# A change to a kernel

A Trainium2 kernel in Tile for eight cores. Each change is traced through the code before it is run; then its result is given, and at the end why.

## The inputs

From the reference program:

~~~python
kernel_name = 'mk_seq_postln_d2_jaxref_r8_c0657c'
~~~

The reference program's inputs, by name, type and shape, before any split over the cores:

~~~text
L0_attn_x: bfloat16 [4, 512, 256]
L0_attn_Wq: bfloat16 [256, 2048]
L0_attn_Wkv: bfloat16 [256, 1024]
L0_attn_Wo: bfloat16 [2048, 256]
L0_ffn_SU_ug: bfloat16 [256]
L0_ffn_SU_dp: bfloat16 [1024]
L0_ffn_Wscale_ug: bfloat16 [2048]
L0_ffn_Wscale_dp: bfloat16 [256]
L0_ffn_W_up: bfloat16 [1024, 256]
L0_ffn_W_gate: bfloat16 [1024, 256]
L0_ffn_W_down: bfloat16 [256, 1024]
L1_attn_w_attn: bfloat16 [256, 768]
L1_attn_w_proj: bfloat16 [256, 256]
L1_ffn_w_gate: bfloat16 [256, 8]
L1_ffn_w_gate_up: bfloat16 [8, 256, 256]
L1_ffn_w_down: bfloat16 [8, 128, 256]
L1_ffn_w_sh_gate_up: bfloat16 [256, 1024]
L1_ffn_w_sh_down: bfloat16 [512, 256]
~~~

## The kernel

This version passes the check below.

~~~python
from contextlib import ExitStack, nullcontext
import numpy as np
import ml_dtypes
import concourse.bass as bass
import concourse.tile as tile
from concourse import mybir
from concourse.kernels.custom_comms.operand import DstId, remote_transfer
from concourse.kernels.custom_comms.mesh import tile_mesh_allgather_device
from concourse.libnrt import (
    TRN2_NUM_CORES_PER_NODE,
    PhysicalAddress,
    get_dma_mask_from_physical,
    logical_to_physical_core_id,
)
F32 = mybir.dt.float32
BF16 = mybir.dt.bfloat16
AF = mybir.ActivationFunctionType
ALU = mybir.AluOpType
LOW, HIGH = 1e-15, 1e15
CHIP = [list(range(8))]
EIGHT = ("core_a", "core_b", "hbm")
def input_shard_spec():
    return {
        "L0_attn_x": (("core_a", "core_b"), None, None),
        "L0_ffn_W_up": (EIGHT, None),
        "L0_ffn_W_gate": (EIGHT, None),
        "L0_ffn_W_down": (EIGHT, None),
        "L0_ffn_Wscale_dp": (EIGHT,),
    }
NODE = TRN2_NUM_CORES_PER_NODE
def _pair_plan(node_id_4):
    phys = [logical_to_physical_core_id(lg, node_id_4, trn_type="TRN2") for lg in range(NODE)]
    plan = {}
    for lg, ps in enumerate(phys):
        pd = phys[lg ^ 1]
        free = get_dma_mask_from_physical(ps, pd)
        engines = [e for e in range(16) if free >> e & 1][:8]
        assert len(engines) == 8
        plan[ps] = (pd, sum(1 << e for e in engines))
    return plan
def _hadamard(n):
    h = np.ones((1, 1), np.float32)
    while h.shape[0] < n:
        h = np.block([[h, h], [h, -h]])
    return h
def _constants():
    eye = np.eye(128, dtype=np.float32)
    had = _hadamard(128)
    rot = np.zeros((128, 128), np.float32)
    for m in range(128):
        if m % 64 < 32:
            rot[m + 32, m] = -1.0
        else:
            rot[m - 32, m] = 1.0
    mats = np.concatenate([eye, rot, had, -had], axis=1)
    inv = 1.0 / 10000.0 ** (np.arange(0, 64, 2, dtype=np.float32) / np.float32(64))
    ang = np.arange(512, dtype=np.float32)[:, None] * inv[None, :].astype(np.float32)
    cos = np.concatenate([np.cos(ang)] * 4, axis=1).T
    sin = np.concatenate([np.sin(ang)] * 4, axis=1).T
    tab = np.zeros((2, 128, 2, 4, 2, 64), np.float32)
    for j in range(2):
        for o in range(2):
            for n, t in enumerate((cos, sin)):
                tab[j, :, n, :, o, :] = t[:, (j ^ o)::2].reshape(128, 4, 64)
    tab = tab.reshape(2, 128, 1024)
    i = np.arange(256)[:, None]
    k = np.arange(256)[None, :]
    full = np.zeros((2, 256, 4, 2, 64), bool)
    for j in range(2):
        full[j, :, :, 0] = (k <= i).reshape(256, 4, 64)
        full[j, :, :, 1] = ((k <= i) if j else (k < i)).reshape(256, 4, 64)
    full = full.reshape(2, 256, 512)
    hidden = 1.0 - full[:, 0:64, 0:128].astype(np.float32)
    p = np.arange(128)
    tri = [hidden[:, p % 64, :]] + [hidden[:, 32 * h + p % 32, :] for h in range(2)]
    eye64 = -1e30 * np.eye(64, dtype=np.float32)
    neg = [eye64[p % 64]] + [eye64[32 * h + p % 32] for h in range(2)]
    neg = np.broadcast_to(np.concatenate(neg, axis=1), (2, 128, 192))
    add = np.where(full, 0.0, -1e38).reshape(2, 2, 128, 512).transpose(0, 2, 1, 3)
    bf = ml_dtypes.bfloat16
    small = np.concatenate([tab] + tri + [neg], axis=2)
    return mats.astype(bf), small.astype(bf), np.ascontiguousarray(add).reshape(2, 128, 1024).astype(bf)
def kernel(tc, ins, outs):
    nc = tc.nc
    out = outs[0]
    V, S, G, T = nc.vector, nc.scalar, nc.gpsimd, nc.tensor
    pid = nc.partition_id()
    par = pid % 2
    other = (pid // 2) * 2 + 1 - par
    mats_np, small_np, add_np = _constants()
    mats_d = nc.inline_tensor(mats_np, name="c_mats")
    small_d = nc.inline_tensor(small_np, name="c_small")
    add_d = nc.inline_tensor(add_np, name="c_add")
    with (
        tc.tile_pool(name="const", bufs=1) as cp,
        tc.tile_pool(name="act", bufs=1) as ap,
        tc.tile_pool(name="work", bufs=2) as wp,
        tc.tile_pool(name="ps_s", bufs=2, space=bass.MemoryType.PSUM) as ps_s,
        tc.tile_pool(name="ps_a", bufs=2, space=bass.MemoryType.PSUM) as ps_a,
        tc.tile_pool(name="ps_b", bufs=2, space=bass.MemoryType.PSUM) as ps_b,
    ):
        banks = {"a": [ps_a], "b": [ps_b], "ab": [ps_a, ps_b]}
        stream = ["a", 0]
        def glued(first):
            return nullcontext() if first else tc.high_priority(offset=1000)
        def on(name):
            stream[0] = name
        stage = tc.tile_pool(name="stage", bufs=1)
        sp_ = stage.__enter__()
        def mtile(shape, dt=F32, name="mt"):
            pools = banks[stream[0]]
            stream[1] += 1
            return pools[stream[1] % len(pools)].tile(shape, dt, tag="m", name=name)
        def otile(shape, name="ot"):
            return mtile(shape, F32, name)
        def stile(shape, name="st"):
            full = ps_s.tile([128, 1024], F32, tag="s", name=name)
            return full[:, 0:512].rearrange("p (u n) -> p u n", u=2)
        zt = cp.tile([128, 512], BF16, name="zt")
        V.memset(zt[:], 0.0)
        warm = ps_s.tile([128, 1024], F32, tag="s", name="warm")
        for _ in range(9):
            T.matmul(warm[:, 0:512], zt[:, 0:128], zt[:], start=True, stop=True)
        mats = cp.tile([128, 512], BF16, name="mats")
        xall = cp.tile([128, 2, 2, 256], BF16, name="xall")
        xv = ins["L0_attn_x"][0].rearrange("(t p j) d -> p t j d", p=128, j=2)
        wkv = cp.tile([128, 2, 1024], BF16, name="wkv")
        wqr = sp_.tile([128, 2, 2048], BF16, name="wqr")
        wq = cp.tile([128, 2, 4, 4, 2, 64], BF16, name="wq")
        small = cp.tile([128, 1600], BF16, name="small")
        wkv_v = ins["L0_attn_Wkv"].rearrange("(k p) n -> p k n", p=128)
        wq_v = ins["L0_attn_Wq"].rearrange("(k p) n -> p k n", p=128)
        ld = nc.scalar.dma_start
        ld2 = nc.sync.dma_start
        ld(out=mats[:], in_=mats_d[:, :])
        ld(out=wkv[:, :, 0:512], in_=wkv_v[:, :, 0:512])
        ld(out=wqr[:, :, 0:512], in_=wq_v[:, :, 0:512])
        for t in range(2):
            for o in range(2):
                src = bass.ds(1 - par, 1) if o else bass.ds(par, 1)
                ld2(out=xall[:, o, t], in_=xv[:, t, src, :].rearrange("p j d -> p (j d)"))
            if t == 0:
                ld2(out=small[:], in_=small_d[bass.ds(par, 1)].rearrange("j p n -> p (j n)"))
        ld2(out=wkv[:, :, 512:1024], in_=wkv_v[:, :, 512:1024])
        for b in range(1, 4):
            ld2(out=wqr[:, :, 512 * b:512 * b + 512], in_=wq_v[:, :, 512 * b:512 * b + 512])
        tab = small[:, 0:1024].rearrange("p (c n) -> p c n", c=2)
        tri = small[:, 1024:1408].rearrange("p (v n) -> p v n", v=3)
        neg = small[:, 1408:1600].rearrange("p (v n) -> p v n", v=3)
        ident = mats[:, 0:128]
        rotm = mats[:, 128:256]
        had = mats[:, 256:384]
        nhad = mats[:, 384:512]
        wo = cp.tile([128, 16, 256], BF16, name="wo")
        wo_v = ins["L0_attn_Wo"].rearrange("(k p) n -> p k n", p=128)
        for b in range(2):
            ld2(out=wo[:, 8 * b:8 * b + 8], in_=wo_v[:, 8 * b:8 * b + 8])
        wud = cp.tile([128, 2, 256], BF16, name="wud")
        ld2(out=wud[:, 0], in_=ins["L0_ffn_W_up"][:, :])
        ld2(out=wud[:, 1], in_=ins["L0_ffn_W_gate"][:, :])
        wdn = cp.tile([32, 1024], BF16, name="wdn")
        ld2(out=wdn[:], in_=ins["L0_ffn_W_down"][:, :])
        sc_ug = cp.tile([128, 2], BF16, name="sc_ug")
        ld2(out=sc_ug[:], in_=ins["L0_ffn_Wscale_ug"].rearrange("(u c p) -> p u c", u=2, p=128)[:, :, bass.ds(pid, 1)].rearrange("p u c -> p (u c)"))
        sc_dp = cp.tile([32, 1], BF16, name="sc_dp")
        ld2(out=sc_dp[:], in_=ins["L0_ffn_Wscale_dp"].rearrange("(p u) -> p u", u=1))
        su_ug = cp.tile([128, 2], BF16, name="su_ug")
        ld2(out=su_ug[:], in_=ins["L0_ffn_SU_ug"].rearrange("(k p) -> p k", p=128))
        su_dp = cp.tile([128, 8], BF16, name="su_dp")
        ld2(out=su_dp[:], in_=ins["L0_ffn_SU_dp"].rearrange("(k p) -> p k", p=128))
        wa = cp.tile([128, 2, 768], BF16, name="wa")
        ld2(out=wa[:], in_=ins["L1_attn_w_attn"].rearrange("(k p) n -> p k n", p=128))
        wpj = cp.tile([128, 2, 256], BF16, name="wpj")
        ld2(out=wpj[:], in_=ins["L1_attn_w_proj"].rearrange("(k p) n -> p k n", p=128))
        wr = cp.tile([128, 2, 8], BF16, name="wr")
        ld2(out=wr[:], in_=ins["L1_ffn_w_gate"].rearrange("(k p) n -> p k n", p=128))
        wgu = cp.tile([128, 2, 8, 256], BF16, name="wgu")
        for k in range(2):
            ld2(out=wgu[:, k], in_=ins["L1_ffn_w_gate_up"][:, 128 * k:128 * k + 128, :].rearrange("e p n -> p e n"))
        wsg = cp.tile([128, 2, 1024], BF16, name="wsg")
        ld2(out=wsg[:], in_=ins["L1_ffn_w_sh_gate_up"].rearrange("(k p) n -> p k n", p=128))
        wd = cp.tile([128, 12, 256], BF16, name="wd")
        ld2(out=wd[:, 0:8], in_=ins["L1_ffn_w_down"].rearrange("e p n -> p e n"))
        ld2(out=wd[:, 8:12], in_=ins["L1_ffn_w_sh_down"].rearrange("(k p) n -> p k n", p=128))
        mhalf = cp.tile([128, 1], F32, name="mhalf")
        V.memset(mhalf[:], -0.5)
        ones = cp.tile([128, 1], F32, name="ones")
        V.memset(ones[:], 1.0)
        onesb = cp.tile([128, 1], BF16, name="onesb")
        V.memset(onesb[:], 1.0)
        PW = (256, 512)
        Pt = []
        for t in range(2):
            Pt.append([])
            for k in range(2):
                p_ = cp.tile([128, 8, PW[t]], BF16, name=f"P{t}{k}")
                z = PW[t] - 128
                G.memset(p_[:, :, z:z + 64], 0.0)
                Pt[t].append(p_)
        v0 = cp.tile([128, 4, 8, 65], BF16, name="v0")
        G.memset(v0[:, :, :, 64:65], 1.0)
        v1 = cp.tile([128, 4, 16, 17], BF16, name="v1")
        G.memset(v1[:, :, :, 16:17], 1.0)
        wkp = cp.tile([128, 2, 16, 32], BF16, name="wkp")
        wqp = cp.tile([128, 2, 16, 32], BF16, name="wqp")
        xT = ap.tile([128, 2, 4, 2, 64], BF16, name="xT")
        kr = ap.tile([128, 4, 512], BF16, name="kr")
        qr = ap.tile([128, 4, 4, 256], BF16, name="qr")
        rec = ap.tile([128, 96], F32, name="rec")
        rec0 = rec[:, 0:64].rearrange("p (t h) -> p t h", t=2)
        rec1 = rec[:, 64:96].rearrange("p (t h) -> p t h", t=2)
        oT = ap.tile([128, 2, 16, 128], BF16, name="oT")
        xb = [ap.tile([128, 2, 256], BF16, name=f"xb{n}") for n in range(4)]
        xl = [ap.tile([128, 2, 256], BF16, name=f"xl{n}") for n in range(2)]
        x1T = ap.tile([128, 2, 2, 128], BF16, name="x1T")
        x2s = ap.tile([128, 2, 2, 128], BF16, name="x2s")
        x3T = ap.tile([128, 2, 2, 128], BF16, name="x3T")
        x2g = [ap.tile([128, 256], BF16, name=f"x2g{t}") for t in range(2)]
        fin = [ap.tile([128, 8, 256], BF16, name=f"fin{t}") for t in range(2)]
        flags = ap.tile([128, 8, 2], BF16, name="flags")
        xo = ap.tile([128, 2, 256], BF16, name="xo")
        aT = ap.tile([128, 2, 8, 128], BF16, name="aT")
        actm = ap.tile([128, 2, 12, 128], BF16, name="actm")
        cmb = ap.tile([128, 2, 8], F32, name="cmb")
        q1 = ap.tile([128, 4, 256], BF16, name="q1")
        k1 = ap.tile([128, 4, 512], BF16, name="k1")
        o1 = ap.tile([128, 2, 256], BF16, name="o1")
        o1T = ap.tile([128, 2, 2, 128], BF16, name="o1T")
        def x_trans(t):
            for o in range(2):
                pt = mtile([128, 2, 128], BF16, "xTp")
                for k in range(2):
                    T.transpose(pt[:, k], xall[:, o, t, 128 * k:128 * k + 128], ident)
                V.tensor_copy(xT[:, :, 2 * t:2 * t + 2, o, :], pt[:].rearrange("p k (a n) -> p k a n", a=2))
        def rope(parts):
            raws, rots = [], []
            for (dst, src_ps, cos, sin, view, eng) in parts:
                raw = wp.tile([128, 512], BF16, tag="raw", name="raw")
                with tc.high_priority(offset=200):
                    S.copy(raw[:], src_ps[:])
                raws.append(raw)
                a = wp.tile([128, 512], BF16, tag="ra", name="ra")
                eng.tensor_tensor(view(a[:]), view(raw[:]), cos, ALU.mult)
                rots.append(a)
            for n, (dst, src_ps, cos, sin, view, eng) in enumerate(parts):
                rp = mtile([128, 512], F32, "rp")
                T.matmul(rp[:], rotm, raws[n][:], start=True, stop=True)
                b_ = wp.tile([128, 512], BF16, tag="rb", name="rb")
                V.tensor_tensor(view(b_[:]), view(rp[:]), sin, ALU.mult)
                done = V.tensor_tensor(dst, view(rots[n][:]), view(b_[:]), ALU.add)
            return done
        def k_part(t, b2, eng=None):
            kp = mtile([128, 512], F32, "kp")
            for bb in range(2):
                b = 2 * b2 + bb
                for k in range(2):
                    T.matmul(kp[:, 256 * bb:256 * bb + 256], wkv[:, k, 128 * b:128 * b + 128], xT[:, k, 2 * t:2 * t + 2].rearrange("p a o n -> p (a o n)"), start=k == 0, stop=k == 1)
            cs = [tab[:, c, 256 * t:256 * t + 256].unsqueeze(1).broadcast_to([128, 2, 256]) for c in range(2)]
            return (kr[:, 2 * b2:2 * b2 + 2, 256 * t:256 * t + 256], kp, cs[0], cs[1], lambda u: u.rearrange("p (b n) -> p b n", b=2), eng or V)
        def k_proj(t, b2):
            rope([k_part(t, b2)])
        def v_proj(a):
            vp = mtile([128, 512], F32, "vp")
            for k in range(2):
                T.matmul(vp[:], xT[:, k, a].rearrange("p o n -> p (o n)"), wkv[:, k, 512:1024], start=k == 0, stop=k == 1)
            S.copy(v0[:, a, :, 0:64], vp[:].rearrange("p (h d) -> p h d", h=8))
        def wq_order(b, eng):
            for k in range(2):
                eng.tensor_copy(wq[:, k, b].rearrange("p i r d -> p r i d"), wqr[:, k, 512 * b:512 * b + 512].rearrange("p (r i d) -> p r i d", r=2, i=4))
        tq = tab.rearrange("p c (a o n) -> p c a o n", a=4, o=2)[:, :, :, 0, :]
        def q_part(t, b, eng=None):
            qp = mtile([128, 512], F32, "qp")
            for i in range(4):
                for k in range(2):
                    T.matmul(qp[:, 128 * i:128 * i + 128], wq[:, k, b, i].rearrange("p r d -> p (r d)"), xT[:, k, 2 * t:2 * t + 2, 0, :], start=k == 0, stop=k == 1)
            cs = [tq[:, c, 2 * t:2 * t + 2, :].unsqueeze(1).broadcast_to([128, 4, 2, 64]) for c in range(2)]
            return (qr[:, b, :, 128 * t:128 * t + 128].rearrange("p i (a n) -> p i a n", a=2), qp, cs[0], cs[1], lambda u: u.rearrange("p (i a n) -> p i a n", i=4, a=2), eng or V)
        def q_proj(t, b):
            return rope([q_part(t, b)])
        UNITS = {0: [(0, 0, 128, 0, True), (1, 192, 64, 64, True)],
                 1: [(0, 0, 128, 128, False), (1, 128, 128, 128, False), (2, 256, 128, 128, True), (3, 448, 64, 192, True)]}
        def p_blocks(P, h, t):
            return [(a, P[:, h, 128 * a:128 * a + 128]) for a in range(2 if t == 0 else 4)]
        def score_units(P, t, mms, scale, variants, pos_of, units=None):
            for (a, off, w, q0, masked) in UNITS[t] if units is None else [UNITS[t][u] for u in units]:
                sp = ps_s.tile([128, 1024], F32, tag="s", name="sp")[:].rearrange("p (r n) -> p r n", r=2)
                so = [sp[:, r, 0:4 * w].rearrange("p (i n) -> p i n", i=4) for r in range(2)]
                if t and len(variants) == 2:
                    T.matmul(sp[:, 0, :], zt[:, 0:128], zt[:], start=True, stop=True)
                todo = [mms(r, a, slice(q0, q0 + w)) for r in range(2)]
                for n in range(len(todo[0])):
                    for r in range(2):
                        isl, kk, qq, pos = todo[r][n]
                        with glued(n + r == 0):
                            T.matmul(so[r][:, isl], kk, qq, start=n == 0, stop=not masked and n == len(todo[0]) - 1, tile_position=pos)
                if masked:
                    for v in variants:
                        for r in range(2):
                            p0 = pos_of(r)
                            rows = 64 if len(variants) == 1 else 32
                            with glued(False):
                              T.matmul(so[r][:, :, 0:64], tri[p0:p0 + rows, v], neg[p0:p0 + rows, v].unsqueeze(1).broadcast_to([rows, 4, 64]), start=False, stop=v == variants[-1], tile_position=(p0, 0))
                S.activation(P[:, :, off:off + w].rearrange("p (r i) n -> p r i n", r=2), sp[:, :, 0:4 * w].rearrange("p r (i n) -> p r i n", i=4), AF.Exp, scale=scale)
        osbs = {}
        def norm0(t, b, r, op):
            if r == 0:
                osbs[t, b] = wp.tile([128, 512], BF16, tag="osb", name="osb")
            osb = osbs[t, b]
            c0 = 8 * b + 4 * r
            V.reciprocal(rec0[:, t, c0:c0 + 4], op[:, :, 64])
            V.tensor_tensor(
                osb[:, 256 * r:256 * r + 256].rearrange("p (h d) -> p h d", h=4), op[:, :, 0:64],
                rec0[:, t, c0:c0 + 4].unsqueeze(2).broadcast_to([128, 4, 64]), ALU.mult)
        def attn0(t, b):
            P = Pt[t][b % 2]
            def mms(r, a, qs):
                h = slice(64 * r, 64 * r + 64)
                return [(slice(0, 4), kr[h, b, 128 * a:128 * a + 128], qr[h, b, :, qs], (64 * r, 0))]
            score_units(P, t, mms, 0.125, [0], lambda r: 64 * r)
        def av0(t, b):
            P = Pt[t][b % 2]
            for r in range(2):
                op = otile([128, 4, 65], "op")
                for i in range(4):
                    blks = p_blocks(P, 4 * r + i, t)
                    for n, (a, l) in enumerate(blks):
                        with glued(i + n == 0):
                            T.matmul(op[:, i], l, v0[:, a, 2 * b + r, :], start=n == 0, stop=n == len(blks) - 1)
                norm0(t, b, r, op)
        def o_trans(t, b):
            tp = mtile([128, 4, 128], BF16, "otp")
            for c in range(4):
                with glued(c == 0):
                    T.transpose(tp[:, c], osbs[t, b][:, 128 * c:128 * c + 128], ident)
            S.copy(oT[:, t, 4 * b:4 * b + 4, :], tp[:])
        def residual(ps, res, low=None):
            T.matmul(ps[:], ident, res, start=True, stop=False)
            if low is not None:
                T.matmul(ps[:], ident, low, start=False, stop=False)
        def layernorm(yy, dst, low=None):
            st = wp.tile([128, 6], F32, tag="st", name="st")
            mv = wp.tile([128, 2], F32, tag="mv", name="mv")
            rs = wp.tile([128, 1], F32, tag="rs", name="rs")
            V.bn_stats(st[:], yy)
            V.bn_aggr(mv[:], st[:])
            V.tensor_scalar(rs[:], mv[:, 1:2], 1e-5, None, ALU.add)
            G.tensor_tensor(rs[:], rs[:], mhalf[:], ALU.pow)
            V.tensor_scalar(dst, yy, mv[:, 0:1], rs[:, 0:1], ALU.subtract, ALU.mult)
            if low is not None:
                full = wp.tile([128, 256], F32, tag="full", name="full")
                V.tensor_scalar(full[:], yy, mv[:, 0:1], rs[:, 0:1], ALU.subtract, ALU.mult)
                G.tensor_tensor(low, full[:], dst, ALU.subtract)
        def to_T(src, dst, rhs=None, n=0):
            raw = mtile([128, 256], F32, "tT")
            for _ in range(n):
                T.matmul(raw[:], zt[:, 0:128], rhs, start=True, stop=True)
            pt = raw[:].bitcast(BF16)[:, 0:256].rearrange("p (k n) -> p k n", k=2)
            for k in range(2):
                T.transpose(pt[:, k], src[:, 128 * k:128 * k + 128], ident)
            V.tensor_copy(dst, pt)
        def wo_ln(t):
            aps = mtile([128, 256], F32, "aps")
            residual(aps, xall[:, 0, t])
            for c in range(16):
                T.matmul(aps[:], oT[:, t, c], wo[:, c], start=False, stop=c == 15)
            layernorm(aps[:], xb[0][:, t], xl[0][:, t])
            to_T(xb[0][:, t], x1T[:, t], oT[:, t, 14:16], 8 if t else 0)
        def glu(dst, gu):
            th = wp.tile([128, 256], F32, tag="th", name="th")
            S.activation(th[:], gu[:, 0], AF.Tanh, scale=0.5)
            m = wp.tile([128, 256], BF16, tag="gm", name="gm")
            V.scalar_tensor_tensor(m[:], th[:], 1.0, gu[:, 0], ALU.add, ALU.mult)
            V.scalar_tensor_tensor(dst, m[:], 0.5, gu[:, 1], ALU.mult, ALU.mult)
        def ffn0(t, gw):
            for c2 in range(4):
                gu = otile([128, 2, 256], "gu")
                for u in range(2):
                    for cc in range(2):
                        c = 2 * c2 + cc
                        for k in range(2):
                            w0 = 256 * k + 128 * (1 - u)
                            T.matmul(gu[:, u, 128 * cc:128 * cc + 128], gw[:, c, w0:w0 + 128], x1T[:, t, k], start=k == 0, stop=k == 1)
                glu(aT[:, t, 2 * c2:2 * c2 + 2].rearrange("p c n -> p (c n)"), gu)
            dn = mtile([128, 256], F32, "dn")
            residual(dn, xb[0][:, t], xl[0][:, t])
            for c in range(8):
                T.matmul(dn[:], aT[:, t, c], gw[:, :, 512 + 32 * c:512 + 32 * c + 32], start=False, stop=c == 7)
            layernorm(dn[:], xb[1][:, t], xl[1][:, t])
            to_T(xb[1][:, t], x2s[:, t], aT[:, t, 6:8], 8 if t else 0)
        plans = [_pair_plan(0), _pair_plan(1)]
        def exchange(t, cc, sem):
            for arm in tc.SwitchCoreId([mybir.EngineType.Pool], n=NODE if plans[0] == plans[1] else 4 * NODE):
                dst, engines = plans[arm.node_id_4 & 1][arm.pa.phys]
                pa = PhysicalAddress.from_phys(dst)
                cc.remote_dma_fused([remote_transfer(
                    dst_ids=[DstId(rid=pa.rid, pnc=pa.pnc)], dma_engine_mask=engines, remote_sem=sem.sem,
                    src=x2s[:, t].rearrange("p k n -> p (k n)"), dst=x2g[t][:])])
            cc.wait_inc(sem, 8, acquire=[x2g[t][:]])
        def q_one(t):
            qp = mtile([128, 4, 128], F32, "q1p")
            for g in range(4):
                for k in range(2):
                    T.matmul(qp[:, g], wqp[:, k, 4 * g:4 * g + 4, :].rearrange("p h d -> p (h d)"), x2s[:, t, k], start=k == 0, stop=k == 1)
            (S.copy if t else V.tensor_copy)(q1[:, :, 128 * t:128 * t + 128], qp[:])
        def kv_one(t, o):
            src = x2g[t][:].rearrange("p (k n) -> p k n", k=2) if o else x2s[:, t]
            kp = mtile([128, 4, 128], F32, "k1p")
            for g in range(4):
                for k in range(2):
                    T.matmul(kp[:, g], wkp[:, k, 4 * g:4 * g + 4, :].rearrange("p h d -> p (h d)"), src[:, k], start=k == 0, stop=k == 1)
            (S.copy if t or o else V.tensor_copy)(k1[:, :, 256 * t:256 * t + 256].rearrange("p g (a o n) -> p g a o n", a=2, o=2)[:, :, :, o, :], kp[:].rearrange("p g (a n) -> p g a n", a=2))
            vp = mtile([128, 2, 256], F32, "v1p")
            hs = slice(64 * o, 64 * o + 64)
            for aa in range(2):
                for k in range(2):
                    T.matmul(vp[hs, aa], src[:, k, 64 * aa:64 * aa + 64], wa[:, k, 512:768], start=k == 0, stop=k == 1, tile_position=(0, 64 * o))
            V.tensor_copy(v1[hs, 2 * t:2 * t + 2, :, 0:16], vp[hs].rearrange("p a (h d) -> p a h d", h=16))
        def qkv1(t):
            q_one(t)
            kv_one(t, 0)
            kv_one(t, 1)
        def norm1(t, rp_, op):
            rv = rec1[:, t, 8 * rp_:8 * rp_ + 8]
            V.reciprocal(rv, op[:, :, 16])
            for r in range(2):
                V.tensor_tensor(
                    o1[:, t].rearrange("p (g x d) -> p g x d", g=4, x=4)[:, :, 2 * rp_ + r, :],
                    op[:, 4 * r:4 * r + 4, 0:16],
                    rv[:, 4 * r:4 * r + 4].unsqueeze(2).broadcast_to([128, 4, 16]), ALU.mult)
        def attn1(t, rp_, units=None):
            P = Pt[t][rp_]
            def mms(r, a, qs):
                p0 = 32 * (2 * rp_ + r)
                hs = slice(p0, p0 + 32)
                return [(g, k1[hs, g, 128 * a:128 * a + 128], q1[hs, g, qs], (p0, 0)) for g in range(4)]
            score_units(P, t, mms, 0.25, [1, 2], lambda r: 32 * (2 * rp_ + r), units)
        def av1(t, rp_):
            P = Pt[t][rp_]
            op = otile([128, 8, 17], "op1")
            for r in range(2):
                for g in range(4):
                    blks = p_blocks(P, 4 * r + g, t)
                    for n, (a, l) in enumerate(blks):
                        with glued(r + g + n == 0):
                            T.matmul(op[:, 4 * r + g], l, v1[:, a, 4 * g + 2 * rp_ + r, :], start=n == 0, stop=n == len(blks) - 1)
            norm1(t, rp_, op)
        def proj_ln(t):
            to_T(o1[:, t], o1T[:, t])
            pj = mtile([128, 256], F32, "pj")
            residual(pj, xb[1][:, t], xl[1][:, t])
            for k in range(2):
                T.matmul(pj[:], o1T[:, t, k], wpj[:, k], start=False, stop=k == 1)
            layernorm(pj[:], xb[2][:, t])
            to_T(xb[2][:, t], x3T[:, t], o1T[:, t], 8 if t else 0)
        def router(t):
            lg = mtile([128, 8], F32, "lg")
            for k in range(2):
                T.matmul(lg[:], x3T[:, t, k], wr[:, k], start=k == 0, stop=k == 1)
            lgs = wp.tile([128, 8], F32, tag="lgs", name="lgs")
            V.tensor_copy(lgs[:], lg[:])
            m8 = wp.tile([128, 8], F32, tag="m8", name="m8")
            V.max(m8[:], lgs[:])
            nm = wp.tile([128, 1], F32, tag="nm", name="nm")
            V.tensor_scalar(nm[:], m8[:, 0:1], -1.0, None, ALU.mult)
            ee = wp.tile([128, 8], F32, tag="ee", name="ee")
            S.activation(ee[:], lgs[:], AF.Exp, bias=nm[:, 0:1])
            sel = wp.tile([128, 8], F32, tag="sel", name="sel")
            sm = wp.tile([128, 1], F32, tag="sm", name="sm")
            V.scalar_tensor_tensor(sel[:], lgs[:], m8[:, 1:2], ee[:], ALU.is_ge, ALU.mult, accum_out=sm[:])
            V.reciprocal(sm[:], sm[:])
            V.tensor_scalar(cmb[:, t], sel[:], sm[:, 0:1], 0.5, ALU.mult, ALU.mult)
        def moe(t):
            wsv = wsg[:].rearrange("p k (u c n) -> p k c u n", u=2, c=4)
            if t:
                on("a")
            router(t)
            if t:
                mo = mtile([128, 256], F32, "mo")
                residual(mo, xb[2][:, t])
            on("b")
            done = []
            n = 4 if t else 2
            def flip(act, e0, copy):
                pt = mtile([128, n, 128], BF16, "actT")
                for c in range(n):
                    T.transpose(pt[:, c], act[:, c], ident)
                copy(actm[:, t, e0:e0 + n], pt[:])
                done.extend(range(e0, e0 + n))
                if t:
                    down(e0 + n == 8)
            def down(final):
                for e in done:
                    T.matmul(mo[:], actm[:, t, e], wd[:, e], start=False, stop=final and e == done[-1])
                done.clear()
            last = None
            for e0 in [8, 0, 4] if t else [8, 10, 0, 2, 4, 6]:
                if t:
                    gu = ps_s.tile([128, 1024], F32, tag="s", name="gu")
                else:
                    gu = mtile([128, 512], F32, "gu")
                gv = gu[:].rearrange("p (c u n) -> p c u n", c=n, u=2)
                for h in range(0, n, 2):
                    e = e0 + h
                    for k in range(2):
                        w = wgu[:, k, e:e + 2, :].rearrange("p c (u n) -> p c u n", u=2) if e < 8 else wsv[:, k, e - 8:e - 6]
                        T.matmul(gv[:, h:h + 2], x3T[:, t, k], w, start=k == 0, stop=k == 1)
                th = wp.tile([128, n, 128], F32, tag=f"th{t}", name="th")
                S.activation(th[:], gv[:, :, 0], AF.Tanh, scale=0.5)
                m = wp.tile([128, n, 128], BF16, tag=f"gm{t}", name="gm")
                V.scalar_tensor_tensor(m[:], th[:], 1.0, gv[:, :, 0], ALU.add, ALU.mult)
                act = wp.tile([128, n, 128], BF16, tag=f"act{t}", name="act")
                if e0 < 8 and not t:
                    for c in range(n):
                        V.scalar_tensor_tensor(act[:, c], m[:, c], cmb[:, t, e0 + c:e0 + c + 1], gv[:, c, 1], ALU.mult, ALU.mult)
                elif e0 < 8:
                    uc = wp.tile([128, n, 128], BF16, tag=f"uc{t}", name="uc")
                    for c in range(n):
                        S.activation(uc[:, c], gv[:, c, 1], AF.Copy, scale=cmb[:, t, e0 + c:e0 + c + 1])
                    V.tensor_tensor(act[:], m[:], uc[:], ALU.mult)
                else:
                    V.scalar_tensor_tensor(act[:], m[:], 0.5, gv[:, :, 1], ALU.mult, ALU.mult)
                if last:
                    flip(*last)
                last = (act, e0, S.copy if e0 == 8 or not t else V.tensor_copy)
            flip(*last)
            if not t:
                mo = mtile([128, 256], F32, "mo")
                residual(mo, xb[2][:, t])
                down(True)
            layernorm(mo[:], xo[:, t])
        ov = out.rearrange("b (t p j) d -> t p b (j d)", p=128, j=2)
        def store(t):
            for b in range(2):
                (nc.sync, nc.scalar)[b].dma_start(
                    out=ov[t, :, 2 * b:2 * b + 2],
                    in_=fin[t][:, 4 * b:4 * b + 4].rearrange("p (b j) d -> p b (j d)", j=2))
        def finish(t, cc, sem):
            inc = cc.remote_dma_broadcast_einops(fin[t][:], xo[:, t], remote_sem=sem, repeat="R p f -> S p R f")
            cc.wait_inc(sem, inc, acquire=[fin[t][:]])
            store(t)
        def guard(cc, sem):
            good = wp.tile([128, 96], F32, tag="good", name="good")
            V.tensor_scalar(good[:], rec[:], LOW, None, ALU.is_ge)
            both = wp.tile([128, 96], F32, tag="good", name="both")
            cnt = wp.tile([128, 1], F32, tag="cnt", name="cnt")
            V.scalar_tensor_tensor(both[:], rec[:], HIGH, good[:], ALU.is_le, ALU.mult, accum_out=cnt[:])
            flag = cp.tile([128, 2], BF16, name="flag")
            V.tensor_scalar(flag[:], cnt[:, 0:1].broadcast_to([128, 2]), 95.5, None, ALU.is_lt)
            inc = cc.remote_dma_broadcast_einops(flags[:], flag[:], remote_sem=sem, repeat="R p f -> S p R f")
            cc.wait_inc(sem, inc, acquire=[flags[:]])
        def count_bad():
            tot = mtile([1, 16], F32, "tot")
            T.matmul(tot[:], onesb[:], flags[:].rearrange("p r f -> p (r f)"), start=True, stop=True)
            bad = cp.tile([1, 1], F32, name="bad")
            V.reduce_max(bad[:], tot[:], axis=mybir.AxisListType.X)
            badi = cp.tile([1, 1], mybir.dt.int32, name="badi")
            V.tensor_copy(badi[:], bad[:])
            return badi
        def slow_rows(sl, lhs, keys, pos, hide, scale, vs, dst):
            sp = mtile([128, 512], F32, "slow_s")
            T.matmul(sp[:], lhs, keys, start=True, stop=True, tile_position=pos)
            sm = sl.tile([128, 512], F32, tag="sm", name="slow_m")
            V.tensor_tensor(sm[:], sp[:], hide, ALU.add)
            mx = sl.tile([128, 1], F32, tag="mx", name="slow_x")
            V.reduce_max(mx[:], sm[:], axis=mybir.AxisListType.X)
            V.tensor_scalar(sm[:], sm[:], mx[:, 0:1], None, ALU.subtract)
            pe = sl.tile([128, 512], BF16, tag="pe", name="slow_e")
            S.activation(pe[:], sm[:], AF.Exp, scale=scale)
            pt = mtile([128, 4, 128], BF16, "slow_t")
            for a in range(4):
                T.transpose(pt[:, a], pe[:, 128 * a:128 * a + 128], ident)
            ps = sl.tile([128, 4, 128], BF16, tag="ps", name="slow_p")
            V.tensor_copy(ps[:], pt[:])
            for a in range(4):
                T.matmul(dst, ps[:, a], vs(a), start=a == 0, stop=a == 3)
        def slow_path(sl):
            hide = sl.tile([128, 2, 512], BF16, name="slow_h")
            nc.sync.dma_start(out=hide[:], in_=add_d[bass.ds(par, 1)].rearrange("j p (t n) -> p (j t) n", t=2))
            on("a")
            for t in range(2):
                qs = slice(128 * t, 128 * t + 128)
                for b in range(4):
                    for r in range(2):
                        hs = slice(64 * r, 64 * r + 64)
                        on("b")
                        op = otile([128, 4, 65], "slow_o")
                        on("a")
                        for i in range(4):
                            slow_rows(sl, qr[hs, b, i, qs], kr[hs, b, :], (64 * r, 0), hide[:, t], 0.125, lambda a: v0[:, a, 2 * b + r, :], op[:, i])
                        norm0(t, b, r, op)
                    o_trans(t, b)
                wo_ln(t)
                ffn0(t, gw)
            for t in range(2):
                tile_mesh_allgather_device(tc, fin[t][:], x2s[:, t].rearrange("p k n -> p (k n)"), "R p f -> S p R f", replica_groups=CHIP)
                V.tensor_copy(x2g[t][:], fin[t][:, bass.ds(other, 1), :].rearrange("p r n -> p (r n)"))
            for t in range(2):
                qkv1(t)
            for t in range(2):
                qs = slice(128 * t, 128 * t + 128)
                for rp_ in range(2):
                    on("b")
                    op = otile([128, 8, 17], "slow_o1")
                    on("a")
                    for r in range(2):
                        p0 = 32 * (2 * rp_ + r)
                        hs = slice(p0, p0 + 32)
                        for g in range(4):
                            slow_rows(sl, q1[hs, g, qs], k1[hs, g, :], (p0, 0), hide[:, t], 0.25, lambda a: v1[:, a, 4 * g + 2 * rp_ + r, :], op[:, 4 * r + g])
                    norm1(t, rp_, op)
                proj_ln(t)
                moe(t)
                tile_mesh_allgather_device(tc, fin[t][:], xo[:, t], "R p f -> S p R f", replica_groups=CHIP)
                store(t)
        def ffn_prep():
            sug = cp.tile([128, 2], F32, name="sug")
            V.tensor_scalar(sug[:], su_ug[:], 1.0 / 16.0, None, ALU.mult)
            sud = cp.tile([128, 8], F32, name="sud")
            V.tensor_scalar(sud[:], su_dp[:], 1.0 / 32.0, None, ALU.mult)
            scf = cp.tile([128, 2], F32, name="scf")
            V.tensor_copy(scf[:], sc_ug[:])
            sdf = cp.tile([32, 1], F32, name="sdf")
            V.tensor_copy(sdf[:], sc_dp[:])
            wus = cp.tile([128, 2, 256], BF16, name="wus")
            for u in range(2):
                V.tensor_scalar(wus[:, u], wud[:, u], scf[:, u:u + 1], None, ALU.mult)
            wds = cp.tile([32, 1024], BF16, name="wds")
            V.tensor_scalar(wds[:], wdn[:], sdf[:, 0:1], None, ALU.mult)
            mine = cp.tile([128, 768], BF16, name="mine")
            pt = mtile([128, 2, 2, 128], BF16, "upT")
            for u in range(2):
                for k in range(2):
                    T.transpose(pt[:, k, u], wus[:, u, 128 * k:128 * k + 128], ident)
            wT = cp.tile([128, 2, 256], BF16, name="wT")
            V.tensor_copy(wT[:], pt[:].rearrange("p k u n -> p k (u n)"))
            hp = mtile([128, 2, 256], F32, "hp")
            for f in range(2):
                for k in range(2):
                    T.matmul(hp[:, f], nhad if f and k else had, wT[:, k], start=k == 0, stop=k == 1)
            for f in range(2):
                V.tensor_scalar(mine[:, 256 * f:256 * f + 256], hp[:, f], sug[:, f:f + 1], None, ALU.mult)
            pd = mtile([128, 8, 32], BF16, "dT")
            for c in range(8):
                T.transpose(pd[:, c], wds[:, 128 * c:128 * c + 128], ident[0:32, 0:32])
            dT = cp.tile([128, 8, 32], BF16, name="dT_sb")
            V.tensor_copy(dT[:], pd[:])
            hd = mtile([128, 8, 32], F32, "hd")
            for i in range(8):
                for c in range(8):
                    T.matmul(hd[:, i], nhad if bin(i & c).count("1") % 2 else had, dT[:, c], start=c == 0, stop=c == 7)
            V.tensor_tensor(mine[:, 512:768].rearrange("p (i o) -> p i o", i=8), hd[:], sud[:].unsqueeze(2).broadcast_to([128, 8, 32]), ALU.mult)
            return mine
        gw = cp.tile([128, 8, 768], BF16, name="gw")
        with tc.collective(replica_groups=CHIP, shared_outs=[gw[:]] + [t_[:] for t_ in x2g + fin + [flags]], sems=6) as cc:
            on("ab")
            x_trans(0)
            wq_order(0, V)
            rope([k_part(0, 0), q_part(0, 0)])
            for b in range(1, 4):
                wq_order(b, G)
            attn0(0, 0)
            q_proj(0, 1)
            v_proj(0)
            v_proj(1)
            attn0(0, 1)
            k_proj(0, 1)
            placed = q_proj(0, 2)
            av0(0, 0)
            attn0(0, 2)
            q_proj(0, 3)
            av0(0, 1)
            with tc.issue_after(placed.ins):
                mine = ffn_prep()
            inc = cc.remote_dma_broadcast_einops(gw[:], mine[:], remote_sem=cc.sems[0], repeat="R p f -> S p R f")
            cc.wait_inc(cc.sems[0], inc, acquire=[gw[:]])
            G.memset(wkp[:], 0.0)
            G.tensor_copy(wkp[:, :, :, 0:16], wa[:, :, 256:512].rearrange("p k (h d) -> p k h d", h=16))
            G.memset(wqp[:], 0.0)
            G.tensor_copy(wqp[:, :, :, 0:16], wa[:, :, 0:256].rearrange("p k (h d) -> p k h d", h=16))
            attn0(0, 3)
            o_trans(0, 0)
            o_trans(0, 1)
            av0(0, 2)
            av0(0, 3)
            o_trans(0, 2)
            o_trans(0, 3)
            on("b")
            wo_ln(0)
            ffn0(0, gw)
            exchange(0, cc, cc.sems[1])
            q_one(0)
            kv_one(0, 0)
            on("a")
            x_trans(1)
            k_proj(1, 0)
            q_proj(1, 0)
            q_proj(1, 1)
            v_proj(2)
            v_proj(3)
            attn0(1, 0)
            k_proj(1, 1)
            attn0(1, 1)
            q_proj(1, 2)
            av0(1, 0)
            q_proj(1, 3)
            attn0(1, 2)
            av0(1, 1)
            o_trans(1, 0)
            attn0(1, 3)
            av0(1, 2)
            o_trans(1, 1)
            av0(1, 3)
            o_trans(1, 2)
            o_trans(1, 3)
            on("b")
            wo_ln(1)
            ffn0(1, gw)
            exchange(1, cc, cc.sems[2])
            q_one(1)
            kv_one(1, 0)
            on("a")
            kv_one(0, 1)
            for rp_ in range(2):
                attn1(0, rp_)
            for rp_ in range(2):
                av1(0, rp_)
            proj_ln(0)
            for units in ((0, 1), (2, 3)):
                for rp_ in range(2):
                    attn1(1, rp_, units)
                    if units == (0, 1) and rp_ == 1:
                        on("b")
                        kv_one(1, 1)
                        on("a")
            for rp_ in range(2):
                av1(1, rp_)
            with tc.high_priority(offset=2000):
                proj_ln(1)
            on("b")
            guard(cc, cc.sems[5])
            moe(0)
            finish(0, cc, cc.sems[3])
            with tc.high_priority(offset=2000):
                moe(1)
            on("a")
            finish(1, cc, cc.sems[4])
            badi = count_bad()
        last = {i.engine: i for i in nc.cur_bb.bb.instructions if i.engine in mybir.ALL_ENGINES}
        with ExitStack() as order:
            for ins_ in last.values():
                order.enter_context(tc.issue_after(ins_))
            count = nc.values_load(badi[:], min_val=0, max_val=128)
        stage.__exit__(None, None, None)
        with tc.tile_pool(name="slow", bufs=1) as sl:
            with tc.If(count != 0):
                slow_path(sl)
~~~

## The check

Each version is built for the chip and then run in the instruction-level simulator with its race detector on. The run must end, and the outputs must be finite and agree with the reference within bounds. A version can fail by a data race, a semaphore race, a deadlock, NaN or inf, wrong values, a read of memory that it has not written, or a refusal by the build. The simulator fills memory that was never written with NaN and refuses most reads of bytes that still belong to an earlier tile. Tile gives a tile its slot at its first write; tiles of one tag take their slots in the order in which the code first writes them, while other ready work may be reordered; a deadlock over slots is found when the kernel is built. The race detector takes semaphore waits and drains, with what follows from them, as order. Queue order serves between TensorE's matmuls and transposes, except in the row-tile case below; on another engine it does not order a compute instruction's write after an earlier compute instruction's read, whatever the distance. It also counts as data races, when nothing orders them, two engines on one PSUM bank and 32-partition quadrant, reads included; two matmuls from different row tiles of one tiling mode into one bank and quadrant; and two Pool instructions in which different Q7 cores both read or both write the same 16 partitions, the cores being counted from each operand's start partition. A wait on an engine's compute instruction covers its earlier compute instructions. Most reads of SBUF or PSUM bytes last written under another tensor's name are refused, padding included.

## Change 1, to the kernel above

~~~diff
--- before.py
+++ after.py
@@ -126,24 +126,27 @@
         xv = ins["L0_attn_x"][0].rearrange("(t p j) d -> p t j d", p=128, j=2)
         wkv = cp.tile([128, 2, 1024], BF16, name="wkv")
         wqr = sp_.tile([128, 2, 2048], BF16, name="wqr")
-        wq = cp.tile([128, 2, 4, 4, 2, 64], BF16, name="wq")
         small = cp.tile([128, 1600], BF16, name="small")
         wkv_v = ins["L0_attn_Wkv"].rearrange("(k p) n -> p k n", p=128)
         wq_v = ins["L0_attn_Wq"].rearrange("(k p) n -> p k n", p=128)
         ld = nc.scalar.dma_start
         ld2 = nc.sync.dma_start
-        ld(out=mats[:], in_=mats_d[:, :])
-        ld(out=wkv[:, :, 0:512], in_=wkv_v[:, :, 0:512])
+        ld(out=mats[:, 0:256], in_=mats_d[:, 0:256])
         ld(out=wqr[:, :, 0:512], in_=wq_v[:, :, 0:512])
-        for t in range(2):
+        ld(out=wkv[:, :, 0:256], in_=wkv_v[:, :, 0:256])
+        def ld_x(t):
             for o in range(2):
                 src = bass.ds(1 - par, 1) if o else bass.ds(par, 1)
                 ld2(out=xall[:, o, t], in_=xv[:, t, src, :].rearrange("p j d -> p (j d)"))
-            if t == 0:
-                ld2(out=small[:], in_=small_d[bass.ds(par, 1)].rearrange("j p n -> p (j n)"))
+        ld_x(0)
+        ld2(out=small[:], in_=small_d[bass.ds(par, 1)].rearrange("j p n -> p (j n)"))
+        ld2(out=wqr[:, :, 512:1024], in_=wq_v[:, :, 512:1024])
         ld2(out=wkv[:, :, 512:1024], in_=wkv_v[:, :, 512:1024])
-        for b in range(1, 4):
+        ld2(out=wkv[:, :, 256:512], in_=wkv_v[:, :, 256:512])
+        for b in range(2, 4):
             ld2(out=wqr[:, :, 512 * b:512 * b + 512], in_=wq_v[:, :, 512 * b:512 * b + 512])
+        ld2(out=mats[:, 256:512], in_=mats_d[:, 256:512])
+        ld_x(1)
         tab = small[:, 0:1024].rearrange("p (c n) -> p c n", c=2)
         tri = small[:, 1024:1408].rearrange("p (v n) -> p v n", v=3)
         neg = small[:, 1408:1600].rearrange("p (v n) -> p v n", v=3)
@@ -264,15 +267,12 @@
             for k in range(2):
                 T.matmul(vp[:], xT[:, k, a].rearrange("p o n -> p (o n)"), wkv[:, k, 512:1024], start=k == 0, stop=k == 1)
             S.copy(v0[:, a, :, 0:64], vp[:].rearrange("p (h d) -> p h d", h=8))
-        def wq_order(b, eng):
-            for k in range(2):
-                eng.tensor_copy(wq[:, k, b].rearrange("p i r d -> p r i d"), wqr[:, k, 512 * b:512 * b + 512].rearrange("p (r i d) -> p r i d", r=2, i=4))
         tq = tab.rearrange("p c (a o n) -> p c a o n", a=4, o=2)[:, :, :, 0, :]
         def q_part(t, b, eng=None):
             qp = mtile([128, 512], F32, "qp")
             for i in range(4):
                 for k in range(2):
-                    T.matmul(qp[:, 128 * i:128 * i + 128], wq[:, k, b, i].rearrange("p r d -> p (r d)"), xT[:, k, 2 * t:2 * t + 2, 0, :], start=k == 0, stop=k == 1)
+                    T.matmul(qp[:, 128 * i:128 * i + 128], wqr[:, k, 512 * b:512 * b + 512].rearrange("p (r i d) -> p i r d", r=2, i=4)[:, i], xT[:, k, 2 * t:2 * t + 2, 0, :], start=k == 0, stop=k == 1)
             cs = [tq[:, c, 2 * t:2 * t + 2, :].unsqueeze(1).broadcast_to([128, 4, 2, 64]) for c in range(2)]
             return (qr[:, b, :, 128 * t:128 * t + 128].rearrange("p i (a n) -> p i a n", a=2), qp, cs[0], cs[1], lambda u: u.rearrange("p (i a n) -> p i a n", i=4, a=2), eng or V)
         def q_proj(t, b):
@@ -654,10 +654,7 @@
         with tc.collective(replica_groups=CHIP, shared_outs=[gw[:]] + [t_[:] for t_ in x2g + fin + [flags]], sems=6) as cc:
             on("ab")
             x_trans(0)
-            wq_order(0, V)
-            rope([k_part(0, 0), q_part(0, 0)])
-            for b in range(1, 4):
-                wq_order(b, G)
+            rope([k_part(0, 0, G), q_part(0, 0)])
             attn0(0, 0)
             q_proj(0, 1)
             v_proj(0)
~~~

### Trace

1. The hunks in order:
   - Loads: the `wq` tile goes. `mats` and `wkv` are loaded in new pieces, `wqr` in a new order, and `xall` goes through a new helper `ld_x`.
   - `wq_order` goes, and `q_part` takes its stationary operand straight from `wqr`, as a [128, 2, 64] view.
   - In the main body the `wq_order` calls go, and `k_part(0, 0, G)` moves one rope product (tag `ra`) to Pool.

2. Loads: is every byte still written before it is read?
   - `mats`: `ld(out=mats[:, 0:256]...)` and `ld2(out=mats[:, 256:512]...)` cover columns 0-511. `ident` is 0:128 and `rotm` 128:256, both in the first piece. `had` (256:384) and `nhad` (384:512) are in the second.
   - `wkv`: 0:256 on the scalar queue, then 512:1024 and 256:512 on sync, so 0-1023 is complete.
   - `wqr`: 0:512, 512:1024, then b=2 gives 1024:1536 and b=3 gives 1536:2048. Nothing is missing and nothing is written twice.
   - `xall`: `ld_x(0)` writes [0,0] and [1,0] of (o, t), and `ld_x(1)` writes [0,1] and [1,1]. The source index is `par` for o=0 and `1 - par` for o=1, as before.
   - `small` is loaded once, between them.

   Every load is traced before the compute that reads it, so each reader gets a data dependency on its own piece.

3. Do readers that need two pieces wait for both? `k_part(t, b2)` reads `wkv[:, k, 128 * b:128 * b + 128]` with b = 2*b2+bb. For b2=0 that is columns 0-255, the first piece. For b2=1 it is 256-511, the sync piece. `v_proj` reads 512:1024, one piece. `residual(aps, xall[:, 0, t])` at t=1 needs `ld_x(1)`, traced earlier. Completion order among DMAs is not assumed anywhere: each consumer waits on its own DMA, which matters because the Trainium skill's DMA page says DMAs on one queue are not ordered by completion.

4. Can the late loads close a cycle? All moved loads are first writes to single-buffer tiles, and they read only input or inline DRAM. None depends on compute. `ffn_prep` waits for the second half of `mats`, and that load waits for no compute. No cycle forms.

5. `q_part`: does the new view name the same weights? The removed copy made `wq[k, b, i, r, d]` equal to `wqr[k, 512*b + 256*r + 64*i + d]`, through `(r i d)` with r=2, i=4, d=64. The new view splits the same 512 columns as `(r i d)`, permutes to `p i r d`, and takes `[:, i]`.
   - b=0, i=0: columns 0-63, then 256-319.
   - b=1, i=2: 512+128 = 640-703, then 896-959.
   - b=3, i=3: 1536+192 = 1728-1791, then 1984-2047, the last column of the tile.

   These are the same 128 weights in the same (r d) order, so output partition 64*r+d is unchanged and `kr`'s pairing with `qr` holds.

6. Is a two-dimensional free pattern legal for the stationary operand? It starts at partition 0, and dim 0 steps one row (2 x 2048 elements). The later dims are [256, 2] and [1, 64], all inside one partition's row. The skill's SBUF page describes an operand as a start address plus several step/count pairs, and lists TensorE's stationary bf16 operand among those measured with a later step. The contraction is 128 and the column count 2*64 = 128, matching 128 output partitions; the output has 128 columns and the moving `xT[:, k, 2t:2t+2, 0, :]` gives 2*64 = 128. Steps of 1 and 256 fit 16 bits. FWL chunks are 32 columns, so each lies inside one 64-column run; whether the builder treats a two-piece weight specially is not printed. The flatten used on `wq` cannot be written here because r is not adjacent, and the new line does not attempt it.

7. What waits went with the removed copies? Before, V (b=0) or G (b=1..3) waited for the `wqr` DMA and TensorE waited for the copy. Now TensorE reads `wqr` itself, so Tile gives it the DMA wait directly. No write to `wqr` follows its load, so no write-after-read is opened there.

8. Lifetime: `wqr` lives in the `stage` pool, closed by `stage.__exit__` before the `slow` pool opens. Its last reader was a Pool copy near the start; now it is the matmuls of `q_proj(1, 3)`. That call is traced well before the exit, and `slow_path` uses `qr` and `kr`, not `wqr`. Reused bytes wait for the tile's release, which depends on all accessors. A remaining use of `wq` would be a name error: `wq_order` and the matmul were its only users, while `wq_v` and `wqp` are other names.

9. `k_part(0, 0, G)`: in `rope` the engine executes only `eng.tensor_tensor(view(a[:]), view(raw[:]), cos, ALU.mult)`. `a` and `raw` are bf16 [128, 512] SBUF tiles, and `cos` is a broadcast view of `small`, also SBUF. In `rope`, PSUM is read only by `S.copy` and by `V.tensor_tensor(view(rp[:]), ...)`, so the ban on GpSimd in PSUM is respected. Shapes are [128, 2, 256] on all three.

10. Do the Pool neighbours conflict? Before it stand the memsets of `Pt`, `v0` and `v1`; afterwards come `wkp` and `wqp`. Every operand starts at partition 0 over 128 partitions, so core k always handles 16k to 16k+15. The product's bytes are disjoint from those tiles. Its input comes from S and its result goes to V's final add, both cross-engine dependencies that Tile covers.

11. Slots of `ra` and `raw`, two each: the first rope writes ra0 (G) and ra1 (V), and the next, in `q_proj(0, 1)`, reuses an `ra` slot after the V add that read the tile in it. First-write order follows code order. G needs `raw` from S and `small` from sync, neither of which needs `ra`. No slot deadlock follows.

12. PSUM rotation: `wq_order` made no `mtile` call, so the `stream[1]` count and the bank sequence are unchanged. `placed` still names the last V add of `q_proj(0, 2)`. SBUF falls by 2*4*4*2*64*2 = 8192 bytes per partition.

13. Weighing: no missing byte, no unordered pair, no cycle and no changed weight was found. The riskiest new access is the two-piece stationary read from `wqr`; `rearrange("p (r i d) -> p i r d", r=2, i=4)[:, i]` keeps it within one row with 128 columns in the former order. The remaining doubt is a builder check on that operand's rank. The forecast is a pass.

Verdict before the run: it passes the check (chance of passing: 85 in 100).

### Result

The version was refused by the build.

~~~text
AssertionError: matmul: the stationary operand (lhsT) lowers to [[4096, 128], [256, 2], [1, 64]], which must be a [K, M] pattern with exactly one free dimension (got 3 dims including the partition dim); slice or rearrange lhsT so its free dims merge (the compiler back end: "RHS AP can only have one free dimension")
~~~

## Trying a fix

The message says that `matmul` got a stationary operand lowered to [[4096, 128], [256, 2], [1, 64]], three dims with the partition dim, where one free dim is required. This is the `wqr` view in `q_part`. A partition row holds 2 x 2048 = 4096 elements. `(r i d)` with i=4 and d=64 puts r 256 elements apart, so `[:, i]` leaves r (256, 2) and d (1, 64), which cannot merge. Step 6 of the trace accepted that layout. Change 1 set it off by replacing the packed `wq[:, k, b, i]`, where r and d are adjacent. A repair can offer plain 64-column runs, and must then still put run r on output partitions 64*r to 64*r+63. One matmul per r does that without the copies. Other printed stationary operands, `wkv` and `wqp` among them, still merge to one free dim.

~~~diff
--- before.py
+++ after.py
@@ -272,6 +272,8 @@
             qp = mtile([128, 512], F32, "qp")
             for i in range(4):
-                for k in range(2):
-                    T.matmul(qp[:, 128 * i:128 * i + 128], wqr[:, k, 512 * b:512 * b + 512].rearrange("p (r i d) -> p i r d", r=2, i=4)[:, i], xT[:, k, 2 * t:2 * t + 2, 0, :], start=k == 0, stop=k == 1)
+                for r in range(2):
+                    w0 = 512 * b + 256 * r + 64 * i
+                    for k in range(2):
+                        T.matmul(qp[64 * r:64 * r + 64, 128 * i:128 * i + 128], wqr[:, k, w0:w0 + 64], xT[:, k, 2 * t:2 * t + 2, 0, :], start=k == 0, stop=k == 1, tile_position=(0, 64 * r))
             cs = [tq[:, c, 2 * t:2 * t + 2, :].unsqueeze(1).broadcast_to([128, 4, 2, 64]) for c in range(2)]
             return (qr[:, b, :, 128 * t:128 * t + 128].rearrange("p i (a n) -> p i a n", a=2), qp, cs[0], cs[1], lambda u: u.rearrange("p (i a n) -> p i a n", i=4, a=2), eng or V)
~~~

Each stationary operand is now one 64-column run. The two r halves write disjoint PSUM quadrants, and each k pair finishes before the next start in its quadrants, so no partial sum is lost. `kv_one` already uses 64 columns with `tile_position=(0, 64 * o)` over 128 rows. All these matmuls use row tile 0, so queue order serves. The remaining risk is a fault that the build refusal hid, in the split loads or the Pool product; the trace shows none. Chance of passing: 88 in 100.

The patched version passed the check.

The run confirms that single 64-column runs of `wqr` satisfy the build and that the results agree with the reference; the patched version was not run on a chip. The patch cures the fault for the check and keeps the copies out. It gives up one full-width matmul per (i, k): `q_part` now issues 16 of half the columns in place of 8. Packing into `wq` again would also serve, but takes back that part of the change.

## Why change 1 failed

The rule that decides the case is the builder's, and it comes from the message: a matmul's lhsT must be a `[K, M]` pattern with exactly one free dimension. Before the change, the copy into `wq` protected these lines: it laid r and d side by side, so that `"p r d -> p (r d)"` merged them into one run of 128.

On a chip. The build refuses this version, so no program exists and nothing reaches a chip.

The trace in hindsight. Step 6 asked the right question but leaned on evidence that does not answer it, and left the builder's rule open as "not printed": "The skill's SBUF page describes an operand as a start address plus several step/count pairs, and lists TensorE's stationary bf16 operand among those measured with a later step." That measurement is about which partition a later step reaches; it does not promise that the builder takes a stationary operand with two free dims. The step noted that r and d do not flatten, yet took this as harmless. Step 13 kept "a builder check on that operand's rank" as a remaining doubt.

The printed code held a strong hint: the passing version spent eight strided copies (four b, two k) and a tile of 8192 bytes per partition to make `p r d -> p (r d)` possible, while the moving operand stayed multi-dimensional. The column numbers in step 5 hold, and the patched version reads the same columns, one run per r. The printed `kv_one` already showed how to place 64 output partitions at a time, with `tile_position=(0, 64 * o)`.

To carry over. When a change gives a matmul without `perf_mode=DoubleRow` a new lhsT view, for instance by removing the copy that packed it, work out the lowered steps and counts of that view: its free dims must merge into one, even though the moving operand may have several.
